# A change to a kernel

A Trainium2 kernel in raw Bass. Each change is traced through the code before it is run; then its result is given, and at the end why.

## The inputs

The reference program's inputs, by name, type and shape:

~~~text
x: float32 [4, 256, 256]
ctx_512: float32 [4, 256, 64]
L0_xattn_W0: float32 [8, 64, 32]
L0_xattn_a_self0: float32 [8, 32]
L0_xattn_a_neigh0: float32 [8, 32]
L0_xattn_b0: float32 [8, 32]
L0_xattn_W1: float32 [8, 256, 32]
L0_xattn_a_self1: float32 [8, 32]
L0_xattn_a_neigh1: float32 [8, 32]
L0_xattn_b1: float32 [8, 32]
L0_ffn_gate_w: float32 [16, 256]
L0_ffn_w_gate: float32 [16, 256, 176]
L0_ffn_w_up: float32 [16, 256, 176]
L0_ffn_w_down: float32 [16, 176, 256]
L0_ffn_sw_gate: float32 [256, 352]
L0_ffn_sw_up: float32 [256, 352]
L0_ffn_sw_down: float32 [352, 256]
L1_xattn_Wq: float32 [2048, 256]
L1_xattn_w_kc_q: float32 [16, 128, 192]
L1_xattn_w_kc_kv: float32 [16, 128, 64]
L1_xattn_W_qr: float32 [16, 192, 64]
L1_xattn_W_kr: float32 [16, 64, 64]
L1_xattn_Wo: float32 [256, 2048]
L1_ffn_w13: float32 [1408, 256]
L1_ffn_w2: float32 [256, 704]
L1_ffn_norm_w: float32 [704]
~~~

## The kernel

This version passes the check below. Parts that the changes do not touch are left out, as marked.

~~~python
from contextlib import ExitStack
import numpy as np
import concourse.bass as bass
from concourse import mybir
F32 = mybir.dt.float32
F16 = mybir.dt.float16
BF16 = mybir.dt.bfloat16
U32 = mybir.dt.uint32
ALU = mybir.AluOpType
ACT = mybir.ActivationFunctionType
AX_X = mybir.AxisListType.X
P = 128
B, S, D = 4, 256, 256
T = B * S
NT = T // P
TB = S // P
KT = D // P
CD = 64
GH, GO = 8, 32
E, TOPK, IE, CAP = 16, 4, 176, 128
IS = 352
AH, AK, AQ, AR = 16, 128, 192, 64
HID = 704
# ... lines 24 to 27 left out
NO_SLOT = 200.0
ZROW = E * CAP
# ... lines 30 to 33 left out
def mix_order():
    at = {0: [("rows", 1)], 1: [("weights", 0)]}
# ... lines 36 to 44 left out
MIX_AT, MIX = mix_order()
def build(nc, a, out):
    ctx = ExitStack()
    with ctx:
        def sb(name, shape, dt=F32):
            return ctx.enter_context(nc.sbuf_tensor(name, shape, dt))
        def sem(name):
            return ctx.enter_context(nc.semaphore(name))
        bank = [ctx.enter_context(nc.psum_tensor(f"bank{i}", [P, 512], F32)) for i in range(8)]
        X = sb("X", [P, NT, D])
        ident = sb("ident", [P, P])
        identh = sb("identh", [P, P], BF16)
        half = sb("half", [P, 2])
        xlnT = sb("xlnT", [P, KT, T])
# ... lines 59 to 62 left out
        xln = sb("xln", [P, TB, D])
# ... lines 64 to 66 left out
        place = [0]
        def at(shape, rows=P, dt=F32):
            n = int(np.prod(shape)) * (1 if dt is F32 else 0.5)
            lo = place[0]
            place[0] += int(n)
            assert place[0] <= 19200, place[0]
            x = work[0:rows, lo:place[0]]
            x = x if dt is F32 else x.bitcast(dt)
            names = "abcd"[:len(shape)]
            return x.rearrange(f"p ({' '.join(names)}) -> p {' '.join(names)}", **dict(zip(names[1:], shape[1:])))
# ... lines 77 to 105 left out
        place[0] = 0
# ... lines 107 to 109 left out
        rep = sb("rep", [P, NT, E + TOPK])
# ... lines 111 to 113 left out
        wgt = sb("wgt", [P, NT, E])
# ... lines 115 to 122 stand in the diff
        idx = sb("idx", [P, NT, TOPK], U32)
        eq = sb("eq", [P, NT, TOPK, E])
        wk = sb("wk", [P, NT, TOPK])
# ... lines 126 to 135 stand in the diff
        wo = arena[:, 4096:8192].rearrange("p (h d) -> p h d", h=AH)
        kcqT = arena[0:96, 8192:12288].rearrange("p (t n) -> p t n", t=2)
        qrT = arena[0:AR, 12288:15360].rearrange("p (h q) -> p h q", h=AH)
        krT = arena[0:AR, 15360:16384].rearrange("p (h c) -> p h c", h=AH)
        kckv = arena[:, 16384:17408].rearrange("p (h c) -> p h c", h=AH)
        xgT = at([KT, E * CAP])
        keyT = xgT[:, 0, 0:T].rearrange("p (b s) -> p b s", b=B)
        zrow = sb("zrow", [1, D])
        sgs = at([512])
        smid = at([3, 512])
# ... lines 146 to 153 left out
        swd = sb("swd", [P, 3, D])
# ... lines 155 to 165 left out
        sind = early[:, 1152:1280].rearrange("p (t c) -> p t c", t=TB)
# ... lines 167 to 175 stand in the diff
        swu = at([KT, IS])
        nwb = arena[:, 4352:4352 + HID]
# ... lines 178 to 185 stand in the diff
        S2 = sb("S2", [P, 2, TB, 2])
# ... lines 187 to 219 left out
        msq = sb("msq", [P, 1])
# ... lines 221 to 226 stand in the diff
        ld_w0 = sem("ld_w0")
# ... lines 228 to 236 left out
        ld_sh = sem("ld_sh")
        ld_w13 = sem("ld_w13")
# ... lines 239 to 241 left out
        st_z = sem("st_z")
# ... lines 243 to 250 left out
        mix_mm = sem("mix_mm")
# ... lines 252 to 267 left out
        rstd_ready = sem("rstd_ready")
        x1_ready = sem("x1_ready")
        xln_ready = sem("xln_ready")
# ... lines 271 to 287 left out
        route_exp_in = sem("route_exp_in")
# ... lines 289 to 297 stand in the diff
        shm_ready = sem("shm_ready")
        shd_mm = sem("shd_mm")
        shd_add = sem("shd_add")
        exg_mm = sem("exg_mm")
# ... lines 302 to 308 left out
        kvT_mm = sem("kvT_mm")
        kvT_ready = sem("kvT_ready")
        kvb_ready = sem("kvb_ready")
        l2_veps = sem("l2_veps")
# ... lines 313 to 322 left out
        en2_ready = sem("en2_ready")
# ... lines 324 to 330 stand in the diff
        x3_ready = sem("x3_ready")
        wsplit_ready = sem("wsplit_ready")
# ... lines 333 to 355 left out
        zero_ready = sem("zero_ready")
        big_ready = sem("big_ready")
        ld_gu = [sem(f"ld_gu{i}") for i in range(NW)]
        ld_dn = [sem(f"ld_dn{i}") for i in range(NW)]
        g_ld = [sem(f"g_ld{i}") for i in range(8)]
        block = ctx.enter_context(nc.Block())
        @block.sync
        def _(sp):
# ... lines 364 to 368 left out
            def load_rows(g):
                sp.dma_start(X[:, g * TB:(g + 1) * TB, :], rows_of[:, g * TB:(g + 1) * TB, :]).then_inc(ld_x[g], 16)
            sp.dma_start(ident[:, :], a["ident"]).then_inc(ld_ident, 16)
# ... lines 372 to 378 left out
            sp.dma_start(iotaf[:, :], a["iota"]).then_inc(ld_const, 16)
# ... lines 380 to 386 left out
            sp.dma_start(swd[0:IS - 2 * P, 2, :], a["swd"][2 * P:IS, :]).then_inc(ld_ffn0, 16)
            sp.dma_start(wq, a["wq"].rearrange("(h k) d -> k h d", k=P)).then_inc(ld_attn, 16)
            sp.dma_start(wo, a["woT"].rearrange("(h k) d -> k h d", k=P)).then_inc(ld_attn, 16)
            sp.dma_start(kcqT, a["kcqT"].rearrange("(t q) n -> q t n", q=96)).then_inc(ld_attn, 16)
# ... lines 391 to 396 stand in the diff
                                 ).then_inc(ld_gu[e % NW], 16)
# ... lines 398 to 400 left out
            sp.wait_ge(agg_mm, 4 * B)
# ... lines 402 to 408 stand in the diff
            sp.dma_start(nwb[:, :], a["nw"].partition_broadcast(P)).then_inc(ld_w13, 16)
            sp.dma_start(w13f, a["w13T"].rearrange("(k p) n -> p k n", p=P)).then_inc(ld_w13, 16)
# ... lines 411 to 419 stand in the diff
                    load_in(e + NW)
                if e >= 2:
                    sp.wait_ge(exo_ready, e - 2 + 1 + 1)
                    sp.dma_start(eout[(e - 2) * CAP:(e - 1) * CAP, :], eoS[:, e % 2, :]).then_inc(st_eout[e % 2], 16)
                    if e - 2 + NW < E:
                        load_down(e - 2 + NW)
            with sp.Fori(0, B) as b:
                for t in range(TB):
                    sp.wait_ge(f_out, b * TB + (t + 1) + 1)
                    sp.dma_start(out[bass.ds(b * S + t * P, P), :], yt[:, t, :]).then_inc(st_out[t], 16)
            sp.wait_ge(st_out[0], 16 * B + 16)
# ... lines 431 to 437 stand in the diff
            pe.sem_inc(et2_mm, 1)
# ... lines 439 to 456 left out
            def mix_turn(what):
                pe.wait_ge(mix_evac, MIX[what] - 1)
# ... lines 459 to 470 left out
            def rows(k):
# ... lines 472 to 547 left out
            def hidden_transposes(k):
# ... lines 549 to 554 left out
                mm.then_inc(mix_mm, 1)
            def ln_transposes(g):
                pe.wait_ge(xln_ready, 2 * g + 2)
                mix_turn(("normed", g))
# ... lines 559 to 565 stand in the diff
            bias_rows()
# ... lines 567 to 657 left out
            for q in range(4):
                pe.wait_ge(nT_evac, q + 1)
                for j in (2 * q, 2 * q + 1):
                    for t in range(2):
                        c = (j % 2 * 2 + t) * P
                        mm = pe.transpose(bank[q][:, c:c + P], nT[:, j, t * P:(t + 1) * P], ident[:, :])
# ... lines 664 to 691 stand in the diff
                    if e >= 3:
                        pe.wait_ge(ext_evac, e - 2)
                    for j in range(2):
                        mm = pe.transpose(bank[2 + g][0:IH, j * CAP:(j + 1) * CAP], midr[:, g, j * IH:(j + 1) * IH],
# ... lines 696 to 706 left out
            def att_ln_transposes(b):
                pe.wait_ge(l2_xln, b * 2 + 2)
                pe.wait_ge(q_evac, b * 8 + 1)
                for k in range(KT):
                    for t in range(TB):
                        c = k * S + t * P
                        mm = pe.transpose(bank[6][:, c:c + P], xln[:, t, k * P:(k + 1) * P], ident[:, :])
                mm.then_inc(l2_T_mm, 1)
            def att_queries(b, j, first=False):
                pe.wait_ge(l2_T_evac, b + 1)
                pe.wait_ge(q_evac, b * 8 + max(j, 1))
                if j % 2 == 1 and not first:
                    pe.wait_ge(x3_ready, b)
                for k in range(KT):
                    mm = pe.matmul(bank[6 + j % 2][:, 0:S], Nw[:, k, j * P:(j + 1) * P], xT3[:, k, :],
                                   start=k == 0, stop=k == 1)
                mm.then_inc(q_mm, 1)
# ... lines 724 to 766 left out
            def kv_transposes(b):
                pe.wait_ge(kvT_ready, 2 * b)
                for t in range(TB):
                    mm = pe.transpose(bank[6][:, t * P:(t + 1) * P],
# ... lines 771 to 807 stand in the diff
                if not first:
# ... lines 809 to 894 left out
        def _(act):
# ... lines 896 to 985 left out
            for q in range(4):
                act.wait_ge(cT_mm, q + 1)
                act.activation(cT[:, 2 * q:2 * q + 2, :].rearrange("p j q -> p (j q)"), bank[q][:, 0:2 * AQ],
                               ACT.Copy).then_inc(cT_evac, 1)
            for q in range(4):
                act.wait_ge(c_mm, q + 1)
                act.activation(cQ[:, 2 * q:2 * q + 2, :, :].rearrange("p j t c -> p (j t c)"),
                               bank[(4, 5, 0, 1)[q]][0:96, :], ACT.Copy).then_inc(c_evac, 1)
            for q in range(2):
                act.wait_ge(dT_mm, q + 1)
                act.activation(dT[:, 4 * q:4 * q + 4, :].rearrange("p j k -> p (j k)"), bank[2 + q][:, :],
                               ACT.Copy).then_inc(dT_evac, 1)
            for q in range(2):
                act.wait_ge(d_mm, q + 1)
                act.activation(dK[:, 4 * q:4 * q + 4, :].rearrange("p j c -> p (j c)"), bank[4 + q][:, :],
                               ACT.Copy).then_inc(d_evac, 1)
            for q in range(4):
                act.wait_ge(nT_mm, q + 1)
                act.activation(nT[:, 2 * q:2 * q + 2, :].rearrange("p j d -> p (j d)"), bank[q][:, :],
                               ACT.Copy).then_inc(nT_evac, 1)
            act.wait_ge(kvr_ready, 1)
            for q in range(4):
                act.wait_ge(p_mm, q + 1)
                act.activation(Pw[:, 2 * q:2 * q + 2, :].rearrange("p j d -> p (j d)"), bank[4 + q % 2][:, :],
                               ACT.Copy).then_inc(p_evac, 1)
            for q in range(4):
                act.wait_ge(n_mm, q + 1)
# ... lines 1013 to 1031 stand in the diff
                    act.activation(eoS[:, e % 2, :], bank[4 + e % 2][:, 0:D], ACT.Copy).then_inc(exo_ready, 1)
            def att_ln_evac(b):
                act.wait_ge(l2_T_mm, b + 1)
                act.wait_ge(q_mm, b * 8 + 1)
                act.activation(xT3[:, :, :].rearrange("p k s -> p (k s)"), bank[6][:, :],
                               ACT.Copy).then_inc(l2_T_evac, 1)
            def att_query_evac(b, j, first=False):
# ... lines 1039 to 1041 left out
                act.activation(qT[:, j, :], bank[6 + j % 2][:, 0:S], ACT.Copy).then_inc(q_evac, 1)
            def att_back_evac(b, j):
                act.wait_ge(et2_mm, b * 16 + (2 * j + 1) + 1)
                act.wait_ge(cx_mm, b * 8 + max(j, 1))
                act.activation(ET2[:, j % 2, 0, :, :].rearrange("p t s -> p (t s)"), bank[2][:, :],
                               ACT.Copy).then_inc(et2_act, 1)
# ... lines 1048 to 1058 left out
            def ff_in_evac(n, g, first=False):
# ... lines 1060 to 1062 left out
                act.activation(q1T[:, g, :], trs[:, 0:KT * P], ACT.Copy).then_inc(f_q1T, 1)
# ... lines 1064 to 1079 left out
            def ff_back_evac(n, g):
                act.wait_ge(f_q2T_mm, n + 1 + 1)
# ... lines 1082 to 1105 stand in the diff
                    att_exp(b, j)
# ... lines 1107 to 1149 left out
        def _(dve):
# ... lines 1151 to 1157 left out
            steps = [0]
            def link(ins, base=0, alone=False):
                steps[0] += 1
                ins.then_inc(dve_step, 1)
                count = base + steps[0]
                if alone:
                    count = dve.to_reg(count)
                    dve.wait_ge(consts_ready, 1)
                dve.wait_ge(dve_step, count)
            def row(b, t):
                return X[:, bass.ds(b * TB + t, 1), :].rearrange("p o d -> p (o d)")
            def layernorm_stats(b, base, veps_sem, keep_at=None):
                stats, var = (mv[:, :, :], veps[:, :]) if keep_at is None else (
                    fstat[:, keep_at, 0:4].rearrange("p (t c) -> p t c", t=TB), fveps[:, keep_at, :])
                for t in range(TB):
                    link(dve.bn_stats(bnst[:, t, :], row(b, t)), base, not isinstance(b, int))
                link(dve.bn_aggr(stats[:, 0, :], bnst[:, 0, :]), base, not isinstance(b, int))
                link(dve.bn_aggr(stats[:, 1, :], bnst[:, 1, :]), base)
                dve.tensor_scalar(var, stats[:, :, 1], LN_EPS, None, ALU.add).then_inc(veps_sem, 1)
            def layernorm_apply(b, base, rstd_sem, count, dst, signal=None):
                dve.wait_ge(rstd_sem, count)
                for t in range(TB):
                    ins = dve.tensor_scalar(dst[:, t, :], row(b, t), mv[:, t, 0:1], rstd[:, t:t + 1],
                                            ALU.subtract, ALU.mult)
                    if signal is None:
                        link(ins, base)
                    else:
                        ins.then_inc(signal, 1)
# ... lines 1186 to 1240 left out
            def normalise_rows(q):
# ... lines 1242 to 1247 left out
                dve.tensor_tensor(Y[:, k % 2, :, c * P:(c + 1) * P].rearrange("p t (h o) -> p t h o", h=4),
                                  both[:, :, 0:P].rearrange("p t (h o) -> p t h o", h=4),
                                  Ri[:, :, :].unsqueeze(3).to_broadcast([P, TB, 4, GO]), ALU.mult).then_inc(y_ready, 1)
            def feat_bias(k):
                dve.wait_ge(mix_mm, MIX["feat", k])
# ... lines 1253 to 1258 left out
            def elu(k):
                dve.wait_ge(y_exp, k + 1)
                dve.scalar_tensor_tensor(Ee[:, k % 2, :, :], Y[:, k % 2, :, :], 0.0, Ee[:, k % 2, :, :], ALU.max,
                                         ALU.subtract).then_inc(h_ready, 1)
                if k == 2 * B - 1:
# ... lines 1264 to 1274 stand in the diff
            dve.wait_ge(abd_zero, 1)
# ... lines 1276 to 1285 left out
            dve.wait_ge(ld_const, 16 * 3)
# ... lines 1287 to 1293 stand in the diff
                    mask_and_largest(2 * s + 1)
# ... lines 1295 to 1312 left out
                if s % (GH // 2) == 2 and (s + 2) // (GH // 2) < B:
                    adjacency((s + 2) // (GH // 2))
                k, h = divmod(s - 10, GH // 2)
                if h == 0 and B <= k < 2 * B:
                    dve.wait_ge(x1_ready, k - B + 1)
# ... lines 1318 to 1329 stand in the diff
            dve.wait_ge(big_ready, 6)
# ... lines 1331 to 1334 left out
            dve.tensor_tensor(prob[:, :, :], Lp[:, :, 0:E], top8[:, :, 4:5].to_broadcast([P, NT, E]),
                              ALU.subtract).then_inc(route_exp_in, 1)
# ... lines 1337 to 1347 left out
            link(dve.tensor_scalar(ssum[:, :], ssum[:, :], 1e-20, None, ALU.add), base)
            link(dve.reciprocal(srec[:, :], ssum[:, :]), base)
            link(dve.tensor_tensor(wgt[:, :, :], wgt[:, :, :], srec[:, :].unsqueeze(2).to_broadcast([P, NT, E]),
                                   ALU.mult), base)
# ... lines 1352 to 1370 stand in the diff
                                   keytop[:, :, 0:TOPK].unsqueeze(3).to_broadcast([P, NT, TOPK, E]),
                                   ALU.is_equal), base)
# ... lines 1373 to 1378 stand in the diff
                    if e >= 3:
                        dve.wait_ge(exd_mm, e - 2 + 1)
                    dve.tensor_copy(midT[:, (e - 1) % 2, :, :].rearrange("p j c -> p (j c)"),
                                    bank[2 + (e - 1) % 2][0:IH, 0:2 * CAP]).then_inc(ext_evac, 1)
                if e < E:
# ... lines 1384 to 1393 stand in the diff
            def att_ln_apply(b):
                dve.wait_ge(l2_rstd, b + 1)
# ... lines 1396 to 1438 stand in the diff
                dve.wait_ge(et2_mm, b * 16 + (2 * j + 2) + 1)
                dve.wait_ge(cx_mm, b * 8 + max(j, 1))
                dve.tensor_copy(ET2[:, j % 2, 1, :, :].rearrange("p t s -> p (t s)"),
                                bank[3][:, :]).then_inc(et2_dve, 1)
            def att_max(b, j, first=False):
                if not first:
                    dve.wait_ge(ex2_ready, b * 32 + (4 * j - 4) + 1)
                for h in range(2):
                    dve.wait_ge(sc_mm, b * 16 + (2 * j + h + 1))
                    dve.tensor_reduce(nmx[:, j % 2, h, :], bank[h][:, :].rearrange("p (t s) -> p t s", t=TB),
                                      AX_X, ALU.max, negate=True).then_inc(mx_ready, 1)
            def att_context_evac(b, j):
                dve.wait_ge(cx_mm, b * 8 + (j + 1) + 1)
                dve.wait_ge(o_mm, b + 1)
                dve.tensor_copy(cxT[:, j, :], bank[4 + j % 2][:, 0:S]).then_inc(cx_evac, 1)
# ... lines 1454 to 1501 left out
            def ff_result(n, b, t):
                dve.wait_ge(f_o_mm, n + 1 + 1)
                dve.wait_ge(st_out[t], b * 16 + 16)
                dve.scalar_tensor_tensor(yt[:, t, :], bank[7][:, 0:D], is2[:, t:t + 1], row(b, t), ALU.mult,
                                         ALU.add).then_inc(f_out, 1)
# ... lines 1507 to 1538 stand in the diff
                att_back_evac(B - 1, j - 2)
                if j < AH // 2:
# ... lines 1541 to 1594 left out
        def _(pool):
# ... lines 1596 to 1602 left out
            def add_rows(k):
# ... lines 1604 to 1609 stand in the diff
                    root((s + 3) // (GH // 2) + 1, veps_ready, rstd_ready)
                k, h = divmod(s - 9, GH // 2)
# ... lines 1612 to 1617 left out
            for b in range(B):
# ... lines 1619 to 1622 left out
                pool.tensor_tensor(d4, k4, cosd[:, :, :], ALU.mult).then_inc(pool_step, 1)
# ... lines 1624 to 1628 left out
                pool.tensor_tensor(d4[:, :, 0:H2], d4[:, :, 0:H2], t4[:, :, 0:H2], ALU.subtract,
                                   ).then_inc(pool_step, 1)
                pool.tensor_tensor(d4[:, :, H2:CD], d4[:, :, H2:CD], t4[:, :, H2:CD], ALU.add,
# ... lines 1632 to 1639 stand in the diff
                pool.tensor_copy(y, w13f).then_inc(w13_part, 1)
# ... lines 1641 to 1657 stand in the diff
                    for h in range(2):
                        pool.tensor_scalar(E2[:, j % 2, t, h, :], E2[:, j % 2, t, h, :],
                                           R2[:, j % 2, h, t:t + 1], 1.0, ALU.mult,
                                           ALU.mult).then_inc(en2_ready, 1)
            normalise(0, 0)
            normalise(0, 1)
            for b in range(B - 1):
# ... lines 1665 to 1672 stand in the diff
                held = pool.to_reg(n + 1 + 1)
                pool.wait_ge(consts_ready, 1)
                pool.wait_ge(f_g_ready, held)
                if not first:
# ... lines 1677 to 1679 left out
                pool.tensor_tensor(weighed[:, :], gated[:, :], nwb[:, :], ALU.mult).then_inc(f_w_ready, 1)
# ... lines 1681 to 1693 left out
def _layouts(inp):
    f = lambda n: np.asarray(inp[n])
    rows = lambda n: f(n).reshape(T, -1)
# ... lines 1697 to 1746 left out
~~~

## The check

Each version is built for the chip and then run in the instruction-level simulator with its race detector on. The run must end, and the outputs must be finite and agree with the reference within bounds. A version can fail by a data race, a semaphore race, a deadlock, NaN or inf, wrong values, a read of memory that it has not written, or a refusal by the build. The simulator fills memory that was never written with NaN and refuses most reads of bytes that still belong to an earlier tile.

## Change 1, to the kernel above

~~~diff
--- before.py
+++ after.py
@@ -115,8 +115,6 @@
         ssum = sb("ssum", [P, NT])
         srec = sb("srec", [P, NT])
         keep = sb("keep", [P, NT, E])
-        slotf = sb("slotf", [P, NT, E])
-        slotv = sb("slotv", [P, NT, E], F16)
         key = sb("key", [P, NT, E])
         rowof = sb("rowof", [P, E])
         keytop = sb("keytop", [P, NT, 8])
@@ -126,10 +124,11 @@
         upper = sb("upper", [P, P], BF16)
         upperf = sb("upperf", [P, P])
         onesb = sb("onesb", [P, P], BF16)
+        xall = sb("xall", [P, NT, D])
         iotaf = sb("iotaf", [P, CAP])
-        iotah = sb("iotah", [P, CAP], F16)
-        xhi = sb("xhi", [P, NT, D], F16)
-        xlo = sb("xlo", [P, NT, D], F16)
+        partno = sb("partno", [P, 1])
+        aside = sb("aside", [P, NT, TOPK])
+        to_row = sb("to_row", [P, NT, TOPK], U32)
         arena = sb("arena", [P, 17408])
         gath = arena[:, 8192:16384].rearrange("p (j d) -> p j d", j=NT * TOPK)
         wq = arena[:, 0:4096].rearrange("p (h d) -> p h d", h=AH)
@@ -167,9 +166,6 @@
         kvr = sb("kvr", [P, NT, 2, CD])
         w13f = arena[:, 0:KT * 2 * HID].rearrange("p (k n) -> p k n", k=KT)
         w2f = arena[:, 2816:2816 + 6 * D].rearrange("p (k n) -> p k n", k=6)
-        before = place[0]
-        disp = at([NT, E, CAP], dt=F16)
-        place[0] = before
         w13p = at([3, KT, 2 * HID], dt=BF16)
         w2p = at([3, 6, D], dt=BF16)
         swg = at([KT, IS])
@@ -178,8 +174,9 @@
         spare = 4096 + 512 + 3 * 512
         qT = work[:, spare:spare + 2048].rearrange("p (j s) -> p j s", j=AH // 2)
         E2 = work[:, spare + 2048:spare + 4096].rearrange("p (f t h s) -> p f t h s", f=2, t=TB, h=2)
-        ET2 = arena[:, 12288:14336].rearrange("p (f h t s) -> p f h t s", f=2, h=2, t=TB)
-        cxT = arena[:, 14336:16384].rearrange("p (j s) -> p j s", j=AH // 2)
+        ET2 = xall[:, :, :].rearrange("p t d -> p (t d)").rearrange("p (f h t s) -> p f h t s", f=2, h=2, t=TB)
+        cxT = xgT[:, 1, :].rearrange("p (j s) -> p j s", j=AH // 2)
+        slots = arena[:, 8192:8192 + E * D].rearrange("p (e d) -> p e d", e=E)
         xT3 = arena[:, 16384:16896].rearrange("p (k s) -> p k s", k=KT)
         kvb = sb("kvb", [P, TB, CD])
         nmx = sb("nmx", [P, 2, TB, 2])
@@ -221,6 +218,7 @@
         rms = sb("rms", [P, 1])
         unround = sb("unround", [P, 1])
         eout = nc.dram_tensor("eout", (ZROW + 1, D), F32, kind="Internal").ap()
+        xrows = nc.dram_tensor("xrows", (ZROW + 1 + P, D), F32, kind="Internal").ap()
         ld_x = [sem(f"ld_x{g}") for g in range(B)]
         ld_ctxT = sem("ld_ctxT")
         ld_wrow = sem("ld_wrow")
@@ -289,9 +287,10 @@
         route_exp = sem("route_exp")
         sel_ready = sem("sel_ready")
         rank_mm = sem("rank_mm")
-        disp_ready = sem("disp_ready")
-        disp_mm = sem("disp_mm")
-        disp_evac = sem("disp_evac")
+        st_rows = sem("st_rows")
+        ld_slots = [sem(f"ld_slots{i}") for i in range(2)]
+        slot_mm = sem("slot_mm")
+        slot_evac = sem("slot_evac")
         idx_ready = sem("idx_ready")
         shg_mm = sem("shg_mm")
         shs_ready = sem("shs_ready")
@@ -324,7 +323,6 @@
         et2_mm = sem("et2_mm")
         et2_act = sem("et2_act")
         et2_dve = sem("et2_dve")
-        combined = sem("combined")
         cx_mm = sem("cx_mm")
         cx_evac = sem("cx_evac")
         o_mm = sem("o_mm")
@@ -391,6 +389,9 @@
             sp.dma_start(qrT, a["qrT"].rearrange("r (h q) -> r h q", h=AH)).then_inc(ld_attn, 16)
             sp.dma_start(krT, a["krT"].rearrange("r (h c) -> r h c", h=AH)).then_inc(ld_attn, 16)
             sp.dma_start(kckv, a["kckv"].rearrange("k (h c) -> k h c", h=AH)).then_inc(ld_attn, 16)
+            sp.wait_ge(zero_ready, 2)
+            sp.dma_start(xrows[0:ZROW, :].rearrange("(e p) d -> p e d", p=P),
+                         xln[:, 0, :].unsqueeze(1).to_broadcast([P, E, D])).then_inc(st_z, 16)
             def load_in(e):
                 for i, n in enumerate(("wg", "wu")):
                     sp.dma_start(wgu[:, e % NW, :, i * IE:(i + 1) * IE], a[n][e, :, :].rearrange("(k p) n -> p k n", p=P),
@@ -402,7 +403,8 @@
             for e in range(NW):
                 load_in(e)
                 load_down(e)
-            sp.wait_ge(zero_ready, 1)
+            sp.dma_start(swg[:, :, :], a["swg"].rearrange("(k p) n -> p k n", p=P)).then_inc(ld_sh, 16)
+            sp.dma_start(swu[:, :, :], a["swu"].rearrange("(k p) n -> p k n", p=P)).then_inc(ld_sh, 16)
             sp.dma_start(eout[ZROW:ZROW + 1, :], zrow[:, :]).then_inc(st_z, 16)
             sp.wait_ge(n_evac, 4)
             sp.wait_ge(p_evac, 4)
@@ -411,9 +413,11 @@
             sp.dma_start(w2f[:, 0:5, :], a["w2T"][0:5 * P, :].rearrange("(k p) n -> p k n", p=P),
                          ).then_inc(ld_w13, 16)
             sp.dma_start(w2f[0:HID - 5 * P, 5, :], a["w2T"][5 * P:HID, :]).then_inc(ld_w13, 16)
-            sp.wait_ge(disp_mm, 8)
-            sp.dma_start(swg[:, :, :], a["swg"].rearrange("(k p) n -> p k n", p=P)).then_inc(ld_sh, 16)
-            sp.dma_start(swu[:, :, :], a["swu"].rearrange("(k p) n -> p k n", p=P)).then_inc(ld_sh, 16)
+            sp.wait_ge(st_rows, 16 * NT * TOPK)
+            for i in range(2):
+                sp.dma_start(slots[:, 8 * i:8 * i + 8, :],
+                             xrows[8 * i * CAP:(8 * i + 8) * CAP, :].rearrange("(e p) d -> p e d", p=P),
+                             ).then_inc(ld_slots[i], 16)
             for e in range(E + 2):
                 if e + NW < E:
                     sp.wait_ge(exg_mm, e + 1)
@@ -431,7 +435,7 @@
             sp.wait_ge(st_out[1], 16 * B + 16)
             sp.wait_ge(st_eout[0], 16 * (E // 2) + 16)
             sp.wait_ge(st_eout[1], 16 * (E // 2) + 16)
-            sp.wait_ge(st_z, 16)
+            sp.wait_ge(st_z, 32)
         @block.tensor
         def _(pe):
             pe.sem_inc(q_mm, 1)
@@ -559,7 +563,7 @@
                 for k in range(KT):
                     for t in range(TB):
                         c = k * S + t * P
-                        mm = pe.transpose(bank[5][:, c:c + P], xln[:, t, k * P:(k + 1) * P], ident[:, :])
+                        mm = pe.transpose(bank[5][:, c:c + P], xall[:, g * TB + t, k * P:(k + 1) * P], ident[:, :])
                 mm.then_inc(mix_mm, 1)
             rows(0)
             feat(0)
@@ -664,28 +668,52 @@
                 mm.then_inc(n_mm, 1)
             pe.wait_ge(n_evac, 4)
             pe.wait_ge(p_evac, 4)
-            n = 0
-            for g in range(4):
-                pe.wait_ge(disp_ready, (g + 1) * NT)
+            pe.wait_ge(ld_sh, 32)
+            def shared_in(c, i):
+                n = 3 * c + i
+                m = min(P, IS - i * P)
+                pe.wait_ge(shm_ready, max(n - 1, 0))
+                for wt, bk in ((swg, 0), (swu, 2)):
+                    for k in range(KT):
+                        mm = pe.matmul(bank[bk + n % 2][0:m, :], wt[:, k, i * P:i * P + m],
+                                       xlnT[:, k, c * 512:(c + 1) * 512], start=k == 0, stop=k == 1)
+                mm.then_inc(shg_mm, 1)
+            def shared_out(c):
+                pe.wait_ge(shm_ready, 3 * c + 3)
+                for t in range(4):
+                    pe.wait_ge(shd_add, max(c * 4 + t - 1, 0))
+                    for i in range(3):
+                        m = min(P, IS - i * P)
+                        mm = pe.matmul(bank[4 + t % 2][:, 0:D], smid[0:m, i, t * P:(t + 1) * P], swd[0:m, i, :],
+                                       start=i == 0, stop=i == 2)
+                    mm.then_inc(shd_mm, 1)
+            for i in range(3):
+                shared_in(0, i)
+            shared_out(0)
+            def slot_transposes(p):
+                pe.wait_ge(ld_slots[p // 4], 16)
+                if p >= 2:
+                    pe.wait_ge(slot_evac, p - 1)
                 for k in range(KT):
-                    pe.wait_ge(disp_evac, max(n - 1, 0))
-                    for t in range(NT):
-                        for i, part in enumerate((xhi, xlo)):
-                            mm = pe.matmul(bank[n % 2][:, :], part[:, t, k * P:(k + 1) * P],
-                                           disp[:, t, 4 * g:4 * g + 4, :].rearrange("p e s -> p (e s)"),
-                                           start=t == 0 and i == 0, stop=t == NT - 1 and i == 1)
-                    mm.then_inc(disp_mm, 1)
-                    n += 1
-            pe.wait_ge(disp_evac, 8)
+                    for i in range(2):
+                        c = (2 * k + i) * P
+                        mm = pe.transpose(bank[6 + p % 2][:, c:c + P], slots[:, 2 * p + i, k * P:(k + 1) * P], ident[:, :])
+                mm.then_inc(slot_mm, 1)
+            slot_transposes(0)
+            slot_transposes(1)
+            pe.wait_ge(shd_add, 4)
             for e in range(E + 2):
                 if e < E:
                     pe.wait_ge(ld_gu[e % NW], 32 * (e // NW + 1))
+                    pe.wait_ge(slot_evac, e // 2 + 1)
                     if e >= 2:
                         pe.wait_ge(exm_ready, e - 1 + 1)
                     for k in range(KT):
                         mm = pe.matmul(bank[e % 2][:, 0:2 * IE], xgT[:, k, e * CAP:(e + 1) * CAP],
                                        wgu[:, e % NW, k, :], start=k == 0, stop=k == 1)
                     mm.then_inc(exg_mm, 1)
+                    if e % 2 == 1 and e // 2 + 2 < E // 2:
+                        slot_transposes(e // 2 + 2)
                 if 1 <= e <= E:
                     g = (e - 1) % 2
                     pe.wait_ge(exm_ready, e + 1)
@@ -771,37 +799,17 @@
                                       kvr[:, b * TB + t, :, :].rearrange("p a c -> p (a c)"), ident[:, :])
                 mm.then_inc(kvT_mm, 1)
             pe.wait_ge(kvr_ready, 1)
-            pe.wait_ge(ld_sh, 32)
             pe.wait_ge(exm_ready, E + 1)
             pe.wait_ge(exo_ready, E + 1)
-            n = 0
-            for c in range(2):
-                for i in range(3):
-                    m = min(P, IS - i * P)
-                    pe.wait_ge(shm_ready, max(n - 1, 0))
-                    for wt, bk in ((swg, 0), (swu, 2)):
-                        for k in range(KT):
-                            mm = pe.matmul(bank[bk + n % 2][0:m, :], wt[:, k, i * P:i * P + m],
-                                           xlnT[:, k, c * 512:(c + 1) * 512], start=k == 0, stop=k == 1)
-                    mm.then_inc(shg_mm, 1)
-                    if n < B:
-                        kv_transposes(n)
-                    n += 1
-                if c == 1:
-                    pe.wait_ge(kvT_ready, 2 * B)
-                    att_ln_transposes(0)
-                pe.wait_ge(shm_ready, n)
-                for t in range(4):
-                    pe.wait_ge(shd_add, max(c * 4 + t - 1, 0))
-                    for i in range(3):
-                        m = min(P, IS - i * P)
-                        mm = pe.matmul(bank[4 + t % 2][:, 0:D], smid[0:m, i, t * P:(t + 1) * P], swd[0:m, i, :],
-                                       start=i == 0, stop=i == 2)
-                    mm.then_inc(shd_mm, 1)
-                    if c == 1:
-                        att_queries(0, 2 * t, first=True)
-                        att_queries(0, 2 * t + 1, first=True)
-            pe.wait_ge(shd_add, NT)
+            for i in range(3):
+                shared_in(1, i)
+                kv_transposes(i)
+            shared_out(1)
+            kv_transposes(B - 1)
+            pe.wait_ge(kvT_ready, 2 * B)
+            att_ln_transposes(0)
+            for j in range(AH // 2):
+                att_queries(0, j, first=True)
             trs = bank[6][:, :].bitcast(BF16)
             def ff_in_transposes(n, g, first=False):
                 pe.wait_ge(f_q1, n + 1)
@@ -1013,19 +1021,32 @@
                 src = bank[q][:, :].rearrange("p (j t c) -> p t j c", j=2, t=2)
                 dst = Nw[:, :, q * 4 * CD:(q + 1) * 4 * CD].rearrange("p t (j c) -> p t j c", j=2)
                 act.activation(dst, src, ACT.Copy).then_inc(n_evac, 1)
-            for n in range(0, 8, 2):
-                act.wait_ge(disp_mm, n + 1)
-                act.activation(xgT[:, 0, n // 2 * 512:(n // 2 + 1) * 512], bank[n % 2][:, :],
-                               ACT.Copy).then_inc(disp_evac, 1)
-                act.wait_ge(disp_mm, n + 2)
-                act.activation(xgT[:, 1, n // 2 * 512:(n // 2 + 1) * 512], bank[1][:, :],
-                               ACT.Copy).then_inc(disp_evac, 1)
+            def shared_silu(c, i):
+                n = 3 * c + i
+                m = min(P, IS - i * P)
+                act.wait_ge(shg_mm, n + 1)
+                act.wait_ge(shm_ready, n)
+                act.activation(sgs[0:m, :], bank[n % 2][0:m, :], ACT.Silu).then_inc(shs_ready, 1)
+            def slot_columns(p):
+                act.wait_ge(slot_mm, p + 1)
+                act.activation(xgT[:, :, 2 * p * CAP:(2 * p + 2) * CAP],
+                               bank[6 + p % 2][:, :].rearrange("p (k c) -> p k c", k=KT), ACT.Copy,
+                               ).then_inc(slot_evac, 1)
+            def key_columns(b):
+                act.wait_ge(kvT_mm, b + 1)
+                act.activation(keyT[:, b, :], bank[6][:, 0:S], ACT.Copy).then_inc(kvT_ready, 2)
+            for i in range(3):
+                shared_silu(0, i)
+            slot_columns(0)
+            slot_columns(1)
             for e in range(E + 2):
                 if e < E:
                     act.wait_ge(exg_mm, e + 1)
                     if e >= 2:
                         act.wait_ge(ext_mm, e - 1)
                     act.activation(midr[:, e % 2, :], bank[e % 2][:, 0:IE], ACT.Silu).then_inc(exs_ready, 1)
+                    if e % 2 == 1 and e // 2 + 2 < E // 2:
+                        slot_columns(e // 2 + 2)
                 if e >= 2:
                     act.wait_ge(exd_mm, e - 1 + 1)
                     act.wait_ge(st_eout[e % 2], (e - 2) // 2 * 16 + 16)
@@ -1082,24 +1103,15 @@
                 act.activation(q2T[:, g, 0:5 * P], trs[:, 0:5 * P], ACT.Copy).then_inc(act_step, 1)
                 act.activation(q2T[0:HID - 5 * P, g, 5 * P:6 * P], trs[0:HID - 5 * P, 5 * P:6 * P],
                                ACT.Copy).then_inc(f_q2T, 1)
-            act.wait_ge(zero_ready, 2)
-            n = 0
-            for c in range(2):
-                for i in range(3):
-                    m = min(P, IS - i * P)
-                    act.wait_ge(shg_mm, n + 1)
-                    act.wait_ge(shm_ready, n)
-                    act.activation(sgs[0:m, :], bank[n % 2][0:m, :], ACT.Silu).then_inc(shs_ready, 1)
-                    if n < B:
-                        act.wait_ge(kvT_mm, n + 1)
-                        act.activation(keyT[:, n, :], bank[6][:, 0:S], ACT.Copy).then_inc(kvT_ready, 2)
-                    n += 1
+            for i in range(3):
+                shared_silu(1, i)
+                key_columns(i)
+            key_columns(B - 1)
             att_ln_evac(0)
             for j in range(AH // 2):
                 att_query_evac(0, j, first=True)
             att_exp(0, 0, first=True)
             att_exp(0, 1, first=True)
-            act.wait_ge(combined, 1)
             for b in range(B - 1):
                 for j in range(2, AH // 2):
                     att_back_evac(b, j - 2)
@@ -1264,11 +1276,6 @@
                     dve.wait_ge(h_ready, k + 1)
                     xb = X[:, (B - 1) * TB:B * TB, :]
                     dve.tensor_tensor(xb, xb, Ee[:, k % 2, :, :], ALU.add).then_inc(x1_ready, 1)
-            def keep_rows(g):
-                xh = xhi[:, g * TB:(g + 1) * TB, :]
-                dve.wait_ge(xln_ready, 2 * g + 2)
-                link(dve.tensor_copy(xh, xln[:, :, :]))
-                link(dve.tensor_tensor(xlo[:, g * TB:(g + 1) * TB, :], xln[:, :, :], xh, ALU.subtract))
             dve.memset(abd[:, :, :, :], 0.0).then_inc(abd_zero, 1)
             row_places()
             dve.engine_nop().then_inc(pick_ready, 1)
@@ -1287,7 +1294,8 @@
             dve.wait_ge(ld_ident, 16)
             dve.tensor_copy(identh[:, :], ident[:, :]).then_inc(big_ready, 1)
             dve.tensor_copy(upper[:, :], upperf[:, :]).then_inc(big_ready, 1)
-            dve.tensor_copy(iotah[:, :], iotaf[:, :]).then_inc(big_ready, 1)
+            link(dve.scalar_tensor_tensor(iotaf[:, :], iotaf[:, :], 1.0, ident[:, :], ALU.add, ALU.mult))
+            link(dve.tensor_reduce(partno[:, :], iotaf[:, :], AX_X, ALU.add))
             for s in range(PAIRS + TAIL):
                 if s < PAIRS:
                     mask_and_largest(2 * s)
@@ -1318,12 +1326,8 @@
                     layernorm_stats(k - B, 0, veps_ready)
                 k, h = divmod(s - 11, GH // 2)
                 if h == 0 and B <= k < 2 * B:
-                    if k > B:
-                        dve.wait_ge(mix_mm, MIX["normed", k - B - 1])
-                    layernorm_apply(k - B, 0, rstd_ready, B + k - B + 1, xln, xln_ready)
-                k, h = divmod(s - 12, GH // 2)
-                if h == 0 and B <= k < 2 * B:
-                    keep_rows(k - B)
+                    layernorm_apply(k - B, 0, rstd_ready, B + k - B + 1, xall[:, (k - B) * TB:(k - B + 1) * TB, :],
+                                    xln_ready)
             dve.wait_ge(mix_mm, len(MIX))
             base = steps[0]
             steps[0] = 0
@@ -1352,19 +1356,15 @@
             dve.wait_ge(rank_mm, 1)
             rank = bank[6][:, 0:NT * E].rearrange("p (t e) -> p t e", t=NT)
             link(dve.scalar_tensor_tensor(keep[:, :, :], rank, float(CAP), sel[:, :, :], ALU.is_lt, ALU.mult), base)
-            link(dve.scalar_tensor_tensor(slotf[:, :, :], rank, NO_SLOT, keep[:, :, :], ALU.subtract, ALU.mult), base)
-            link(dve.tensor_scalar(slotv[:, :, :], slotf[:, :, :], NO_SLOT, None, ALU.add), base)
-            for g in range(4):
-                for t in range(NT):
-                    dve.tensor_tensor(disp[:, t, 4 * g:4 * g + 4, :],
-                                      iotah[:, :].unsqueeze(1).to_broadcast([P, 4, CAP]),
-                                      slotv[:, t, 4 * g:4 * g + 4].unsqueeze(2).to_broadcast([P, 4, CAP]),
-                                      ALU.is_equal).then_inc(disp_ready, 1)
             link(dve.tensor_tensor(key[:, :, :], rowof[:, :].unsqueeze(1).to_broadcast([P, NT, E]), rank,
                                    ALU.subtract), base)
             link(dve.tensor_tensor(key[:, :, :], key[:, :, :], keep[:, :, :], ALU.mult), base)
             for t in range(NT):
                 link(dve.max(keytop[:, t, :], key[:, t, :]), base)
+            link(dve.tensor_scalar(aside[:, :, :], keytop[:, :, 0:TOPK], 0.0, partno[:, 0:1], ALU.is_equal, ALU.mult), base)
+            link(dve.scalar_tensor_tensor(aside[:, :, :], keytop[:, :, 0:TOPK], -1.0, aside[:, :, :], ALU.mult,
+                                          ALU.add), base)
+            dve.tensor_scalar(to_row[:, :, :], aside[:, :, :], float(ZROW), None, ALU.add).then_inc(idx_ready, 1)
             dve.tensor_scalar(idx[:, :, :], keytop[:, :, 0:TOPK], -1.0, float(ZROW), ALU.mult,
                               ALU.add).then_inc(idx_ready, 1)
             link(dve.tensor_tensor(eq[:, :, :, :], key[:, :, :].unsqueeze(2).to_broadcast([P, NT, TOPK, E]),
@@ -1373,6 +1373,29 @@
             link(dve.tensor_tensor(eq[:, :, :, :], eq[:, :, :, :],
                                    wgt[:, :, :].unsqueeze(2).to_broadcast([P, NT, TOPK, E]), ALU.mult), base)
             link(dve.tensor_reduce(wk[:, :, :], eq[:, :, :, :], AX_X, ALU.add), base)
+            def shared_mid(c, i):
+                n = 3 * c + i
+                rows = min(P, IS - i * P)
+                dve.wait_ge(shs_ready, n + 1)
+                dve.wait_ge(shd_mm, c * 4)
+                dve.tensor_tensor(smid[0:rows, i, :], sgs[0:rows, :], bank[2 + n % 2][0:rows, :],
+                                  ALU.mult).then_inc(shm_ready, 1)
+            def shared_add(t):
+                dve.wait_ge(shd_mm, t + 1)
+                dve.tensor_tensor(X[:, t, :], X[:, t, :], bank[4 + t % 2][:, 0:D],
+                                  ALU.add).then_inc(shd_add, 1)
+            def split_w2(k):
+                rows = min(P, HID - k * P)
+                x = w2f[0:rows, k, :]
+                for part in range(3):
+                    y = w2p[0:rows, part, k, :]
+                    link(dve.tensor_copy(y, x), base)
+                    if part < 2:
+                        link(dve.tensor_tensor(x, x, y, ALU.subtract), base)
+            for i in range(3):
+                shared_mid(0, i)
+            for t in range(4):
+                shared_add(t)
             for e in range(E + 1):
                 if e >= 1:
                     dve.wait_ge(ext_mm, e)
@@ -1384,10 +1407,13 @@
                     dve.wait_ge(exs_ready, e + 1)
                     dve.tensor_tensor(midr[:, e % 2, :], midr[:, e % 2, :], bank[e % 2][:, IE:2 * IE], ALU.mult,
                                       ).then_inc(exm_ready, 1)
-            dve.wait_ge(exg_mm, E)
-            dve.engine_nop().then_inc(zero_ready, 1)
+                if e in (4, 6, 8, 10, 12, 14):
+                    dve.wait_ge(ld_w13, 16 * 4)
+                    split_w2((e - 4) // 2)
+            dve.engine_nop().then_inc(wsplit_ready, 1)
             def combine(t):
                 dve.wait_ge(g_ld[t], 16 * TOPK)
+                dve.wait_ge(shd_add, t + 1)
                 for k in range(TOPK):
                     link(dve.scalar_tensor_tensor(X[:, t, :], gath[:, t * TOPK + k, :], wk[:, t, k:k + 1],
                                                   X[:, t, :], ALU.mult, ALU.add), base)
@@ -1396,43 +1422,24 @@
                 for t in range(TB):
                     dve.tensor_scalar(xln[:, t, :], row(b, t), mv[:, t, 0:1], rstd[:, t:t + 1], ALU.subtract,
                                       ALU.mult).then_inc(l2_xln, 1)
-            def split_w2(k):
-                rows = min(P, HID - k * P)
-                x = w2f[0:rows, k, :]
-                for part in range(3):
-                    y = w2p[0:rows, part, k, :]
-                    link(dve.tensor_copy(y, x), base)
-                    if part < 2:
-                        link(dve.tensor_tensor(x, x, y, ALU.subtract), base)
-            dve.wait_ge(ld_w13, 16 * 4)
+            def merge(g, i):
+                t, k = g * TB + i // TOPK, i % TOPK
+                dve.wait_ge(g_ld[i], (16 * TOPK if i < 4 else 0) + 16 * (g - 1))
+                link(dve.scalar_tensor_tensor(X[:, t, :], gath[:, t * TOPK + k, :], wk[:, t, k:k + 1],
+                                              X[:, t, :], ALU.mult, ALU.add), base)
             dve.wait_ge(st_eout[0], 16 * (E // 2) + 16)
             dve.wait_ge(st_eout[1], 16 * (E // 2) + 16)
-            n = 0
-            for c in range(2):
-                for i in range(3):
-                    rows = min(P, IS - i * P)
-                    dve.wait_ge(shs_ready, n + 1)
-                    dve.wait_ge(shd_mm, c * 4)
-                    dve.tensor_tensor(smid[0:rows, i, :], sgs[0:rows, :], bank[2 + n % 2][0:rows, :],
-                                      ALU.mult).then_inc(shm_ready, 1)
-                    if n == 5:
-                        att_ln_apply(0)
-                    split_w2(n)
-                    if i > 0:
-                        combine(c * 2 + (i - 1))
-                    n += 1
-                for t in range(4):
-                    dve.wait_ge(shd_mm, c * 4 + t + 1)
-                    dve.tensor_tensor(X[:, c * 4 + t, :], X[:, c * 4 + t, :], bank[4 + t % 2][:, 0:D],
-                                      ALU.add).then_inc(shd_add, 1)
-                    if c == 1:
-                        dve.wait_ge(shd_add, NT - 3 + t)
-                        combine(4 + t)
-                if c == 0:
-                    dve.wait_ge(shd_add, 4)
-                    layernorm_stats(0, base, l2_veps)
-            dve.engine_nop().then_inc(wsplit_ready, 1)
-            dve.engine_nop().then_inc(combined, 1)
+            for i in range(3):
+                shared_mid(1, i)
+            combine(0)
+            shared_add(4)
+            shared_add(5)
+            combine(1)
+            layernorm_stats(0, base, l2_veps)
+            shared_add(6)
+            shared_add(7)
+            att_ln_apply(0)
+            dve.wait_ge(shd_add, NT)
             def att_keys(b):
                 dve.tensor_copy(kvb[:, :, :], kvr[:, bass.ds(b * TB, TB), 0, :]).then_inc(kvb_ready, 1)
             def att_back_evac(b, j):
@@ -1507,32 +1514,35 @@
             att_keys(0)
             att_max(0, 0, first=True)
             att_inverse(0, 0, first=True)
+            combine(2)
             att_max(0, 1, first=True)
             att_inverse(0, 1, first=True)
-            base += steps[0]
-            ATT_STEPS = 4
+            combine(3)
             for b in range(B - 1):
-                base2 = b * ATT_STEPS + base
-                steps[0] = 0
                 for j in range(2, AH // 2):
                     att_back_evac(b, j - 2)
                     att_max(b, j)
                     att_context_evac(b, j - 2)
                     if j == 2:
-                        layernorm_stats(b + 1, base2, l2_veps)
+                        if b > 0:
+                            merge(b + 1, 7)
+                        layernorm_stats(b + 1, base, l2_veps)
                     if j == 3:
                         dve.wait_ge(l2_T_mm, b + 1)
                         att_ln_apply(b + 1)
                     att_inverse(b, j)
+                    if j > 2 and b + 2 < B:
+                        merge(b + 2, j - 3)
                 for j in range(2):
                     att_back_evac(b, j + 6)
                     att_max(b + 1, j)
                     att_context_evac(b, j + 6)
                     att_inverse(b + 1, j)
+                    if b + 2 < B:
+                        merge(b + 2, j + 5)
                 att_keys(b + 1)
                 att_add(b)
-                assert steps[0] == ATT_STEPS, steps[0]
-            base += (B - 1) * ATT_STEPS
+            base += steps[0]
             steps[0] = 0
             dve.wait_ge(x3_ready, B)
             for j in range(2, AH // 2 + 2):
@@ -1604,6 +1614,7 @@
                 pool.wait_ge(h_ready, k + 1)
                 xb = X[:, (k - B) * TB:(k - B + 1) * TB, :]
                 pool.tensor_tensor(xb, xb, Ee[:, k % 2, :, :], ALU.add).then_inc(x1_ready, 1)
+            pool.memset(xln[:, 0, :], 0.0).then_inc(zero_ready, 1)
             root(1, veps_ready, rstd_ready)
             for s in range(PAIRS + TAIL):
                 if s % (GH // 2) == 1 and (s + 3) // (GH // 2) < B:
@@ -1632,8 +1643,14 @@
                                    ).then_inc(pool_step, 1)
             pool.wait_ge(pool_step, 5 * B)
             pool.tensor_copy(kvr[:, :, 1, :], kvr[:, :, 0, :]).then_inc(kvr_ready, 1)
+            pool.wait_ge(idx_ready, 1)
+            pool.wait_ge(st_z, 32)
+            for t in range(NT):
+                for k in range(TOPK):
+                    pool.indirect_dma_start(out=xrows[:, :],
+                                            out_offset=bass.IndirectOffsetOnAxis(ap=to_row[:, t, k:k + 1], axis=0),
+                                            in_=xall[:, t, :], in_offset=None).then_inc(st_rows, 16)
             pool.wait_ge(ld_w13, 16 * 4)
-            pool.wait_ge(disp_mm, 8)
             for part in range(3):
                 y = w13p[:, part, :, :]
                 pool.wait_ge(pool_step, 5 * B + part)
@@ -1641,17 +1658,22 @@
                 pool.wait_ge(w13_part, part + 1)
                 if part < 2:
                     pool.tensor_tensor(w13f, w13f, y, ALU.subtract).then_inc(pool_step, 1)
-            pool.wait_ge(idx_ready, 1)
+            def fetch(t, k, signal):
+                pool.indirect_dma_start(out=gath[:, t * TOPK + k, :], out_offset=None, in_=eout[:, :],
+                                        in_offset=bass.IndirectOffsetOnAxis(ap=idx[:, t, k:k + 1], axis=0),
+                                        ).then_inc(signal, 16)
+            def fetch_later(g, i):
+                if i < 4 or g > 2:
+                    pool.wait_ge(g_ld[i], (16 * TOPK if i < 4 else 0) + 16 * (g - 2))
+                fetch(g * TB + i // TOPK, i % TOPK, g_ld[i])
+            pool.wait_ge(idx_ready, 2)
             pool.wait_ge(st_eout[0], 16 * (E // 2) + 16)
             pool.wait_ge(st_eout[1], 16 * (E // 2) + 16)
-            pool.wait_ge(st_z, 16)
-            for t in range(NT):
-                if t == 6:
+            for t in range(4):
+                for k in range(TOPK):
+                    fetch(t, k, g_ld[t])
+                if t == 2:
                     root(1, l2_veps, l2_rstd)
-                for k in range(TOPK):
-                    pool.indirect_dma_start(out=gath[:, t * TOPK + k, :], out_offset=None, in_=eout[:, :],
-                                            in_offset=bass.IndirectOffsetOnAxis(ap=idx[:, t, k:k + 1], axis=0),
-                                            ).then_inc(g_ld[t], 16)
             def normalise(b, j):
                 pool.wait_ge(ri2_ready, b * 8 + (j + 1) + 1)
                 for t in range(TB):
@@ -1665,8 +1687,12 @@
                 root(b + 2, l2_veps, l2_rstd)
                 for j in range(2, AH // 2):
                     normalise(b, j)
+                    if b + 2 < B:
+                        fetch_later(b + 2, j - 2)
                 for j in range(2):
                     normalise(b + 1, j)
+                    if b + 2 < B:
+                        fetch_later(b + 2, j + 6)
             def ff_root(b):
                 root(b + 1, f_veps, f_rstd, fveps[:, b, :], fstat[:, b, 4:6])
             def ff_weigh(n, first=False):
~~~

### Trace

1. Diff inventory, in order.
   - Hunks 115 and 126: drop slotf, slotv, iotah, xhi, xlo. Add xall [P, 8, 256] F32, partno [P, 1], aside, and to_row U32.
   - Hunk 167: drops disp, which shared `work` with w13p, w2p, swg and swu.
   - Hunk 178: ET2 moves to xall, cxT to xgT[:, 1, :]; slots = arena 8192:12288.
   - Hunk 221: DRAM xrows of ZROW+1+P = 2177 rows.
   - Hunks 289 and 324: semaphores st_rows, ld_slots, slot_mm, slot_evac in; disp_ready, disp_mm, disp_evac, combined out.
   - SP hunks: zero fill of xrows under st_z, earlier swg/swu loads, slot loads after st_rows, final st_z of 32.
   - PE hunks: xall transposes into bank 5, shared expert half 0 before the experts, slot transposes in banks 6 and 7, half 1 afterwards.
   - ACT hunks: shared_silu, slot_columns, key_columns; the zero_ready and combined waits go.
   - DVE hunks: keep_rows goes; the iotah copy with its big_ready increment goes; partno, xall apply, to_row, shared halves, split_w2 between experts, merge.
   - Pool hunks: xln memset, 32 scatters, later fetches.

2. Views. ET2 needs 2·2·2·256 = 2048 words per partition and xall has 8·256 = 2048. cxT needs 8·256 = 2048 and xgT[:, 1, :] has E·CAP = 2048. slots needs 16·256 = 4096 and ends at 12288, inside gath. SBUF change per partition: slotf 512, slotv 256, iotah 256, xhi 4096 and xlo 4096 bytes leave (9216); xall 8192, partno 4, aside 128 and to_row 128 enter (8452). The footprint does not grow.

3. Does the zero fill read written bytes? `pool.memset(xln[:, 0, :], 0.0).then_inc(zero_ready, 1)` precedes `sp.wait_ge(zero_ready, 2)`. The other increment (zrow) is in left-out lines; the old code waited for 1 before storing zrow, and its second increment was the removed DVE nop. Two is therefore consistent. The fill covers rows 0 to 2047, everything the slot loads read. st_z reaches 32 with both stores, and Pool waits for 32 before scattering, so fill and scatter are ordered.

4. Row indices. partno = sum of (iota+1)·ident = p+1 if iota runs 0..127 along the row. A kept key gives to_row = ZROW − key. A zero key gives ZROW + p + 1, from 2049 to 2176, inside 2177 rows. `link(...)` orders aside before to_row. Within one scatter the 128 destinations are distinct, which the Trainium skill's DMA page requires of an indirect scatter.

5. Can two scatters meet? There are 1024·4 = 4096 choices and 16·128 = 2048 slots, so at least 2048 choices are dropped into 128 aside rows. Scatters of different (t, k) on one partition then write the same row, and no wait stands between them. The DMA page of the Trainium skill says two DMAs on one queue are not ordered. Nothing reads those rows, so values do not suffer, but an unordered write pair in DRAM is possible. Whether the detector follows dynamic rows is not shown. This stays a possible fault, reached only after idx_ready.

6. Slot pipeline. st_rows must reach 16·32 = 512, which is all scatters. Two loads then signal separate semaphores. slot_transposes(0) and (1) use banks 6 and 7; p = 2 waits for slot_evac 1, p = 7 waits for 6. The expert at e = 0 waits for slot_evac 1, at e = 15 for 8. The ACT loop issues slot_columns(e//2+2) at the same odd e as PE. Rank in bank 6 is read before key, which precedes to_row, st_rows and the loads, so bank 6 is free. This closes.

7. Shared halves. Half 0 has shm_ready counts 1..3, half 1 has 4..6. `dve.wait_ge(shd_mm, c * 4)` covers PE's half 0 reads of smid for c = 1. PE's `shd_add, max(c*4+t-1, 0)` asks for 5 at t = 2 of half 1, after shared_add(4); it asks for 6 at t = 3, after shared_add(5). combine(1), layernorm_stats(0) and shared_add(6) follow, and combine(1) needs only fetches t = 0, 1. Pool's root after t = 2 waits for l2_veps, which does not need t = 3. No cycle appears here.

8. Early swg/swu load. Its old guard was disp_mm 8; now it follows the agg_mm wait. Which early buffers lie at those work offsets is in left-out lines, so this cannot be decided.

9. Late fetches. For b = 0, g = 2, i = 0..7: fetch into t = 4, 5. merge(2, i) waits for 64+16 for i < 4 and 16 for i ≥ 4. For g = 3, fetch_later waits for the previous increment first, and merge waits for 96 or 32. merge(2, 7) stands before layernorm_stats(2) at b = 1, and merge(3, 7) before layernorm_stats(3) at b = 2. The gath range no longer meets ET2 or cxT. This closes.

10. Counting the removed increments. The removed line is `dve.tensor_copy(iotah[:, :], iotaf[:, :]).then_inc(big_ready, 1)`. Its replacements go through link, which increments only dve_step. Is there a wait on big_ready that counted it? `dve.wait_ge(big_ready, 6)` stands at line 1330, directly after the hunk that covers 1318 to 1329, and no hunk alters it. It is executed before the routing arithmetic.

11. Does another added line supply the sixth increment? The added increments go to other semaphores, among them zero_ready, st_z, ld_sh, st_rows, ld_slots, slot_mm, slot_evac, idx_ready, wsplit_ready, the shared semaphores, kvT_ready and g_ld; none to big_ready. Printed increments of big_ready were three (identh, upper, iotah) and are now two. The others are in left-out lines and unchanged. The passing total was at least 6. A wait for 6 on the engine that itself read iotah in the dispatch compare fits a total of exactly 6, meaning every large constant is ready; a larger total would have left that wait open to different increments. With 6 before, the count now stops at 5.

12. Consequence. DVE stops at the wait, so route_exp_in, sel_ready and idx_ready never come. Pool stops at `pool.wait_ge(idx_ready, 1)`, SP at `st_rows` 512, PE at the latest at ld_slots. The run does not end. The scatter overlap of step 5 lies behind this wait and is not reached.

13. Weighing. The lost big_ready increment is met first and, with a total of 6, holds on every schedule; the hidden increments leave some doubt. The aside-row overlap and the early swg load are only possible faults. The forecast is a hang at `dve.wait_ge(big_ready, 6)`.

Verdict before the run: it deadlocks (chance of passing: 24 in 100).

### Result

The version failed with a data race.

~~~text
RaceCondition: Single-core race (core 0)
WRITE(xrows) without proper synchronization with prior op WRITE(xrows) that updates st_rows to 112, but this WRITE only waited on st_rows >= 0. Both are SDMA packets (numbered per (queue, engine) ring, over the whole run, in the order their producers registered them): prior is packet #6 on SWDGE queue 0 (qPoolDynamic) engine 8; current is packet #7 on SWDGE queue 0 (qPoolDynamic) engine 8: same ring (engine 8), but no packet from #6 up to (not including) #7 carries DMB or WB, and a bit on the later packet itself orders nothing before it. Remedy: DMB or WB on the earlier packet (or one between  [cut]
Prior Instruction I-7100 :  PL DMACopy out=[dt.float32@xrows_set:[[256, 2177], [1, 256]]] in=[dt.float32@xall_set+256:[[2048, 128], [1, 256]], dt.uint32@to_row_set+6:[[32, 128], [1, 1]], R[Pool_last_index_7098]] queue=qPoolDynamic mode=Copy oob_is_err=True cce_op=AluOpType.bypass single_packet=False ant_dge_precooked=False  update:S[st_rows]+=16
Current Instruction I-7103 :  PL DMACopy out=[dt.float32@xrows_set:[[256, 2177], [1, 256]]] in=[dt.float32@xall_set+256:[[2048, 128], [1, 256]], dt.uint32@to_row_set+7:[[32, 128], [1, 1]], R[Pool_last_index_7101]] queue=qPoolDynamic mode=Copy oob_is_err=True cce_op=AluOpType.bypass single_packet=False ant_dge_precooked=False  update:S[st_rows]+=16
~~~

## Trying a fix

Step 5 found it. Scatters at `to_row_set+6` and `+7` are t = 1, k = 2 and 3; `st_rows` at 112 marks the seventh. Both drop into row ZROW + p + 1 of `xrows`. Each choice needs its own aside row, which keeps the scatters overlapping.

~~~diff
--- before.py
+++ after.py
@@ -128,4 +128,5 @@
         iotaf = sb("iotaf", [P, CAP])
         partno = sb("partno", [P, 1])
+        asideno = sb("asideno", [P, NT, TOPK])
         aside = sb("aside", [P, NT, TOPK])
         to_row = sb("to_row", [P, NT, TOPK], U32)
@@ -219,5 +220,5 @@
         unround = sb("unround", [P, 1])
         eout = nc.dram_tensor("eout", (ZROW + 1, D), F32, kind="Internal").ap()
-        xrows = nc.dram_tensor("xrows", (ZROW + 1 + P, D), F32, kind="Internal").ap()
+        xrows = nc.dram_tensor("xrows", (ZROW + 1 + P * NT * TOPK, D), F32, kind="Internal").ap()
         ld_x = [sem(f"ld_x{g}") for g in range(B)]
         ld_ctxT = sem("ld_ctxT")
@@ -1295,6 +1296,9 @@
             dve.tensor_copy(identh[:, :], ident[:, :]).then_inc(big_ready, 1)
             dve.tensor_copy(upper[:, :], upperf[:, :]).then_inc(big_ready, 1)
+            link(dve.tensor_scalar(asideno[:, :, :], iotaf[:, 0:NT * TOPK].rearrange("p (t k) -> p t k", t=NT),
+                                   float(P), None, ALU.mult))
             link(dve.scalar_tensor_tensor(iotaf[:, :], iotaf[:, :], 1.0, ident[:, :], ALU.add, ALU.mult))
             link(dve.tensor_reduce(partno[:, :], iotaf[:, :], AX_X, ALU.add))
+            link(dve.tensor_scalar(asideno[:, :, :], asideno[:, :, :], partno[:, 0:1], None, ALU.add))
             for s in range(PAIRS + TAIL):
                 if s < PAIRS:
@@ -1362,5 +1366,6 @@
             for t in range(NT):
                 link(dve.max(keytop[:, t, :], key[:, t, :]), base)
-            link(dve.tensor_scalar(aside[:, :, :], keytop[:, :, 0:TOPK], 0.0, partno[:, 0:1], ALU.is_equal, ALU.mult), base)
+            link(dve.scalar_tensor_tensor(aside[:, :, :], keytop[:, :, 0:TOPK], 0.0, asideno[:, :, :], ALU.is_equal,
+                                          ALU.mult), base)
             link(dve.scalar_tensor_tensor(aside[:, :, :], keytop[:, :, 0:TOPK], -1.0, aside[:, :, :], ALU.mult,
                                           ALU.add), base)
~~~

Aside rows become ZROW + 1 + p + 128·(4t + k), from 2049 to 6144, inside 6145 rows and exact in fp32. No two scatters then share a row. The earlier six scatters raised no race, which suggests that the detector follows actual rows. SBUF gains 128 bytes per partition, within the 764 freed. The range of iota is likely but not printed; the slot loads, experts and late fetches behind the scatters may still hide a fault. Chance of passing: 70 in 100.

The patched version passed the check.

The pass confirms that separate aside rows remove the overlapping writes, and that the slot loads, experts and late fetches behind them satisfy the check; the patched version was not run on a chip. The patch cures the fault with no added order, and costs 3968 more rows of `xrows` and 128 SBUF bytes per partition. "Each choice needs its own aside row" is too strong: a wait between scatters would also order them.

## Why change 1 failed

The deciding rule, from the DMA page of the Trainium skill, is that one queue does not order the writes of two DMAs. Before the change a dropped choice got `NO_SLOT`, matched no slot in `disp`, and was written to no row in DRAM.

On a chip the slot loads read only rows 0 to 2047, so the order of the junk writes changes no result. Only the checker objects (not run on a chip).

The trace in hindsight. Step 5 reached the fault and then demoted it: "This stays a possible fault". Its own figures made the overlap certain: at least 2048 drops fall on 128 rows, and no wait separates the scatters. That the detector follows dynamic rows was indeed not shown, but that doubt did not make the overlap itself any less certain.

Step 10 is sound; steps 11 and 12 went wrong. Step 11 inferred a total of exactly 6 for `big_ready` from the wait's value and from an argument about open waits, without seeing the other increments. The printed code supported only "at least 6 before"; since the wait for 6 still passes with one increment fewer, the earlier total was at least 7. The scatters in the message come after `pool.wait_ge(idx_ready, 1)`, so DVE passed `dve.wait_ge(big_ready, 6)`. The patched version adds no `big_ready` increment and passes. Step 12's statements that DVE stops at the wait, that idx_ready never comes, that Pool stops at its wait for it and that the overlap is not reached are false. The stops of SP and PE that it derives from them fall too, as do step 13's ranking and forecast.

To carry over. When a scatter gives discarded elements a dump row, check that the row differs across every DMA in flight, not only within one, and count drops against rows. An unread row is still a race to this checker.
